# A change to a kernel

A Trainium2 kernel in Tile. Each change is traced through the code before it is run; then its result is given, and at the end why.

## The inputs

The reference program's inputs, by name, type and shape:

~~~text
L0_attn_x: float32 [1, 4096, 256]
L0_attn_Wq: float32 [256, 256]
L0_attn_bq: float32 [256]
L0_attn_Wk: float32 [256, 256]
L0_attn_bk: float32 [256]
L0_attn_Wv: float32 [256, 256]
L0_attn_bv: float32 [256]
L0_attn_Wo: float32 [256, 256]
L0_attn_bo: float32 [256]
L0_attn_dp_w1: float32 [256, 128]
L0_attn_dp_b1: float32 [128]
L0_attn_ln_g: float32 [128]
L0_attn_ln_b: float32 [128]
L0_attn_dp_w2: float32 [128, 1]
L0_attn_dp_b2: float32 [1]
L0_attn_g_w1: float32 [1, 16]
L0_attn_g_b1: float32 [16]
L0_attn_g_w2: float32 [16, 1]
L0_attn_g_b2: float32 [1]
L0_ffn_w_shared_in: float32 [256, 512]
L0_ffn_w_shared_out: float32 [256, 256]
L0_ffn_w1_shared: float32 [256, 512]
L0_ffn_w2: float32 [8, 256, 256]
L0_ffn_w_gate: float32 [256, 8]
L0_ffn_gate_bias: float32 [8]
L0_c: float32 [1, 256]
L0_wmod: float32 [256, 1536]
L1_attn_Wq: float32 [256, 256]
L1_attn_Wk: float32 [256, 256]
L1_attn_Wv: float32 [256, 256]
L1_attn_Wb: float32 [256, 4]
L1_attn_Wgamma: float32 [256, 4]
L1_attn_rot_logit: float32 [4]
L1_attn_conv_q: float32 [256, 4]
L1_attn_conv_k: float32 [256, 4]
L1_attn_conv_v: float32 [256, 4]
L1_attn_o_norm_w: float32 [64]
L1_attn_Wo: float32 [256, 256]
L1_attn_frac_conv_w: float32 [4, 256, 2]
L1_attn_frac_gate_w: float32 [256, 1]
L1_attn_frac_gate_b: float32 [1]
L1_attn_mixer_norm_w: float32 [256]
L1_ffn_weight_q: int8 [256, 256]
L1_ffn_weight_scale: float32 [256]
L1_ffn_bias: float32 [256]
L1_c: float32 [1, 256]
L1_wmod: float32 [256, 1536]
~~~

## The kernel

This version passes the check below. Parts that the changes do not touch are left out, as marked.

~~~python
from contextlib import ExitStack
import concourse.bass as bass
import concourse.tile as tile
from concourse import mybir
from concourse._compat import with_exitstack
F32 = mybir.dt.float32
BF16 = mybir.dt.bfloat16
I8 = mybir.dt.int8
I32 = mybir.dt.int32
AF = mybir.ActivationFunctionType
ALU = mybir.AluOpType
AX = mybir.AxisListType
PSUM = bass.MemoryType.PSUM
P = 128
S = 4096
C = 256
NT = S // P
NB = S // 512
MASKED = -1e30
LN_EPS = 1e-5
ROUND = 12582912.0
K_ID = 0
K_ONE = K_ID + P
K_RANK = K_ONE + 1
K_N = K_RANK + 8
C_QK = 0
C_KQ = C_QK + P
C_N = C_KQ + P
D_INC = 0
D_NM0 = D_INC + P
D_NM0T = D_NM0 + P
D_MT = D_NM0T + P
D_CH = D_MT + 4 * P
D_N = D_CH + 4
def _constants():
    import numpy as np
    i = np.arange(P)
    a, b = i[:, None], i[None, :]
    chunk = (a // 32) == (b // 32)
    def level(s):
        return ((a >> (s + 1)) == (b >> (s + 1))) & (((a >> s) & 1) == 1) & (((b >> s) & 1) == 0)
    k = np.zeros((P, K_N), np.float32)
    k[:, K_ID : K_ID + P] = np.eye(P)
    k[:, K_ONE] = (i % 32) == 16
    k[:, K_RANK : K_RANK + 8] = 8 - np.arange(8)
    causal = np.zeros((P, C_N), np.float32)
    causal[:, C_QK : C_QK + P] = np.where(b > a, MASKED, 0.0)
    causal[:, C_KQ : C_KQ + P] = np.where(a > b, MASKED, 0.0)
    delta = np.zeros((P, D_N), np.float32)
    delta[:, D_INC : D_INC + P] = chunk & (a <= b)
# ... lines 51 to 60 left out
class _Net:
    def __init__(self, ctx, tc, a, out):
        self.ctx, self.tc, self.nc, self.a, self.out = ctx, tc, tc.nc, a, out
        self.n = 0
    def t(self, pool, shape, tag, dt=F32, bufs=None):
        self.n += 1
        more = {} if bufs is None else {"bufs": bufs}
        return pool.tile(shape, dt, tag=tag, name=f"{tag}_{self.n}", **more)
    def rows(self, pool, vec, n, tag):
        t = self.t(pool, [P, n], tag)
        self.nc.sync.dma_start(out=t, in_=vec.partition_broadcast(P))
        return t
    def cols(self, pool, vec, n, tag):
        t = self.t(pool, [P, n], tag)
        self.nc.sync.dma_start(out=t, in_=vec.rearrange("(k p) -> p k", p=P))
        return t
    def weight(self, pool, w, n, tag):
        t = self.t(pool, [P, 2, n], tag)
        self.nc.sync.dma_start(out=t, in_=w.rearrange("(k p) n -> p k n", p=P))
        return t
    def power(self, pool, src, n, tag):
        r = self.t(pool, [P, n], tag)
        self.nc.gpsimd.tensor_tensor(r, src, self.mhalf[:, 0:n], ALU.pow)
        return r
    def normed(self, pool, srcs, width, tag):
        nc = self.nc
        st = self.t(pool, [P, 4, 6], tag + "st")
        mv = self.t(pool, [P, 4, 2], tag + "mv")
        for s in range(4):
            nc.vector.bn_stats(st[:, s, :], srcs[s])
            nc.vector.bn_aggr(mv[:, s, :], st[:, s, :])
        ve = self.t(pool, [P, 4], tag + "ve")
        nc.vector.tensor_scalar(ve, mv[:, :, 1], LN_EPS, None, ALU.add)
        rs = self.power(pool, ve, 4, tag + "rs")
        xn = self.t(pool, [P, 4, width], tag + "xn")
        for s in range(4):
            nc.vector.tensor_scalar(
                xn[:, s, :], srcs[s], mv[:, s, 0:1], rs[:, s : s + 1], ALU.subtract, ALU.mult
            )
        return xn
    def transposed(self, psum, tag, src, outs, scale, bias):
        nc = self.nc
        for k in range(2):
            ps = self.t(psum, [P, 512], tag)
            for s in range(4):
                nc.tensor.transpose(
                    ps[:, s * P : (s + 1) * P], src[:, s, k * P : (k + 1) * P], self.ident
                )
            nc.scalar.activation(
                outs[k], ps, AF.Identity, bias=bias[:, k : k + 1], scale=scale[:, k : k + 1]
            )
    def setup(self):
        nc, a = self.nc, self.a
        self.const = cp = self.ctx.enter_context(self.tc.tile_pool(name="const", bufs=1))
        self.k = self.t(cp, [P, K_N], "k")
        nc.sync.dma_start(out=self.k, in_=a["const_k"])
        self.ident = self.k[:, K_ID : K_ID + P]
        self.identb = self.t(cp, [P, P], "identb", BF16)
# ... lines 119 to 121 left out
        with self.tc.tile_pool(name="modw", bufs=2) as wp, self.tc.tile_pool(
            name="modp", bufs=2, space=PSUM
        ) as pp:
            self.mods = [self.modulation(i, wp, pp) for i in range(2)]
    def modulation(self, layer, wp, pp):
        nc, cp = self.nc, self.const
        cvec, wmod = self.a[f"L{layer}_c"], self.a[f"L{layer}_wmod"]
# ... lines 129 to 136 left out
        ps = self.t(pp, [P, 8], "pc")
# ... lines 138 to 147 left out
        col = self.t(cp, [P, 8], f"col{layer}")
        nc.vector.tensor_copy(col, ps)
        for n, name in ((2, "ca"), (6, "cb")):
            nc.vector.tensor_scalar(col[:, n : n + 2], col[:, n : n + 2], 1.0, None, ALU.add)
        m["sa"], m["ca"], m["sb"], m["cb"] = (col[:, 2 * n : 2 * n + 2] for n in range(4))
        for part, name in ((2, "ga"), (5, "gb"), (3, "sbr"), (4, "cbr")):
            if layer == 0 and part in (3, 4):
                continue
            pr = self.t(pp, [P, C], "pr")
# ... lines 157 to 163 left out
            elif name == "cbr":
                nc.vector.tensor_scalar(row, pr, 1.0, None, ALU.add)
            else:
                g = self.t(wp, [P, C], "g")
                nc.vector.tensor_copy(g, pr)
                sign = self.t(wp, [P, C], "sign")
                nc.vector.tensor_scalar(sign, g, 0.0, 2.0, ALU.is_ge, ALU.mult)
                nc.vector.tensor_scalar(sign, sign, -1.0, None, ALU.add)
                ng = self.t(wp, [P, C], "ng")
                nc.vector.tensor_scalar(ng, g, -1.0, 0.25, ALU.mult, ALU.max)
                nc.vector.tensor_tensor(ng, ng, g, ALU.max)
                nc.vector.tensor_tensor(row, sign, ng, ALU.mult)
            m[name] = row
        return m
    def attention(self):
        nc, tc, a = self.nc, self.tc, self.a
        ap_ = self.ctx_attn
        self.hT = self.t(ap_, [P, 2, S], "hT")
        self.gate = self.t(ap_, [P, NT], "gate")
        self.attn_inputs()
        wp = ap_
        self.wqk = []
        for name in ("q", "k"):
            raw = self.weight(wp, a[f"L0_attn_W{name}"], C, "wraw")
            pad = self.t(wp, [P, 2, 4, P], "wpad" + name)
            nc.gpsimd.memset(pad, 0.0)
            for k in range(2):
                nc.gpsimd.tensor_copy(
                    pad[:, k].rearrange("p g (h d) -> p (g h) d", d=32)[:, :, 0:16],
                    raw[:, k, :].rearrange("p (e d) -> p e d", d=16),
                )
            bias = self.t(wp, [P, 4], "bpad" + name)
            nc.vector.memset(bias, 0.0)
            bsrc = a[f"L0_attn_b{name}"].rearrange("(g h d) -> h d g", h=4, d=16)
            for h in range(4):
                nc.sync.dma_start(out=bias[32 * h : 32 * h + 16, :], in_=bsrc[h])
            if name == "q":
                nc.vector.tensor_scalar(bias, bias, 0.25, None, ALU.mult)
            else:
                nc.vector.tensor_tensor(
                    bias, bias, self.k[:, K_ONE : K_ONE + 1].to_broadcast([P, 4]), ALU.add
                )
            self.wqk.append((pad, bias))
        self.wv = self.weight(wp, a["L0_attn_Wv"], C, "wv")
        self.bv = self.rows(wp, a["L0_attn_bv"], C, "bv")
        causal = self.t(wp, [P, C_N], "causal", BF16)
        nc.gpsimd.dma_start(out=causal, in_=a["const_causal"])
        self.qkb = causal[:, C_QK : C_QK + P]
        self.kqb = causal[:, C_KQ : C_KQ + P]
        self.mpads = [self.t(wp, [P, 4, P], f"mpad{i}") for i in range(2)]
        for m in self.mpads:
            nc.gpsimd.memset(m, 0.0)
        self.vbufs = [self.t(wp, [P, NT, 4, 32], f"vbuf{i}") for i in range(2)]
        for v in self.vbufs:
            nc.gpsimd.memset(v, 1.0)
        with ExitStack() as c:
            e = c.enter_context
            self.kqp = e(tc.tile_pool(name="kq", bufs=2))
            self.pexp = e(tc.tile_pool(name="pexp", bufs=4))
            self.small = e(tc.tile_pool(name="asmall", bufs=2))
            self.ps_e = e(tc.tile_pool(name="ps_e", bufs=2, space=PSUM))
            self.ps_m = e(tc.tile_pool(name="ps_m", bufs=2, space=PSUM))
            self.ps_o = e(tc.tile_pool(name="ps_o", bufs=1, space=PSUM))
            self.ps_x = e(tc.tile_pool(name="ps_x", bufs=1, space=PSUM))
            self.kq = {}
            for _ in self.project(0):
                pass
            for _ in self.maxima(0, 0):
                pass
            steps = [(g, T) for g in range(4) for T in range(NB)]
            nxt = None
            for i, (g, T) in enumerate(steps):
                side = []
                if g < 3 and T >= 4:
                    if T == 4:
                        nxt = self.project(g + 1)
                    side += [nxt] * 6
                main = self.weighted(g, T)
                n_main = 4 * (T + 1) + 1
                if i + 1 < len(steps):
                    g2, T2 = steps[i + 1]
                    side += [self.maxima(g2, T2)] * (4 * (T2 + 1) + 1)
                done = 0
                for j in range(n_main):
                    next(main, None)
                    upto = (j + 1) * len(side) // n_main
                    for u in side[done:upto]:
                        next(u, None)
                    done = upto
                for u in [main, *side]:
                    if u is not nxt:
                        for _ in u:
                            pass
                if T == NB - 1 and nxt is not None:
                    for _ in nxt:
                        pass
    def attn_inputs(self):
        nc, tc, a = self.nc, self.tc, self.a
        m = self.mods[0]
        with tc.tile_pool(name="aw", bufs=1) as wp, tc.tile_pool(name="ain", bufs=3) as ip, tc.tile_pool(
            name="aps", bufs=8, space=PSUM
        ) as pp:
            w1 = self.weight(wp, a["L0_attn_dp_w1"], P, "w1")
            b1 = self.rows(wp, a["L0_attn_dp_b1"], P, "b1")
            lng = self.cols(wp, a["L0_attn_ln_g"], 1, "lng")
            lnb = self.cols(wp, a["L0_attn_ln_b"], 1, "lnb")
            w2 = self.t(wp, [P, 1], "w2")
            nc.sync.dma_start(out=w2, in_=a["L0_attn_dp_w2"])
            w2b = self.t(wp, [P, 16], "w2b")
            nc.vector.tensor_copy(w2b, w2.to_broadcast([P, 16]))
            gw1 = self.t(wp, [16, 1], "gw1")
            nc.sync.dma_start(out=gw1, in_=a["L0_attn_g_w1"].rearrange("o j -> j o"))
            gb1 = self.t(wp, [16, 1], "gb1")
            nc.sync.dma_start(out=gb1, in_=a["L0_attn_g_b1"].rearrange("(j o) -> j o", o=1))
            db2 = self.t(wp, [16, 1], "db2")
            nc.sync.dma_start(out=db2, in_=a["L0_attn_dp_b2"].partition_broadcast(16))
            gw2 = self.t(wp, [16, 1], "gw2")
            nc.sync.dma_start(out=gw2, in_=a["L0_attn_g_w2"])
            gb2 = self.rows(wp, a["L0_attn_g_b2"], 1, "gb2")
            gbias = self.t(wp, [16, 1], "gbias")
            nc.vector.tensor_tensor(gbias, db2, gw1, ALU.mult)
            nc.vector.tensor_tensor(gbias, gbias, gb1, ALU.add)
            glog = self.t(wp, [P, NT], "glog")
            xs = a["L0_attn_x"].rearrange("o (n p) c -> p (o n) c", p=P)
            for b in range(NB):
                x4 = self.t(ip, [P, 4, C], "x4")
                nc.sync.dma_start(out=x4, in_=xs[:, 4 * b : 4 * b + 4, :])
                xn = self.normed(ip, [x4[:, s, :] for s in range(4)], C, "a")
                cols = slice(512 * b, 512 * (b + 1))
                self.transposed(
                    pp, "ps", xn, [self.hT[:, k, cols] for k in range(2)], m["ca"], m["sa"]
                )
                ph = self.t(pp, [P, 4, P], "ps")
                for s in range(4):
                    for k in range(2):
                        nc.tensor.matmul(
                            ph[:, s, :],
                            self.hT[:, k, 512 * b + s * P : 512 * b + (s + 1) * P],
                            w1[:, k, :],
                            start=(k == 0),
                            stop=(k == 1),
                        )
                hd = self.t(ip, [P, 4, P], "hd")
                nc.vector.tensor_tensor(hd, ph, b1.unsqueeze(1).to_broadcast([P, 4, P]), ALU.add)
                hn = self.normed(ip, [hd[:, s, :] for s in range(4)], P, "d")
                pt = self.t(pp, [P, 512], "ps")
                for s in range(4):
                    nc.tensor.transpose(pt[:, s * P : (s + 1) * P], hn[:, s, :], self.ident)
                gel = self.t(ip, [P, 512], "gel")
                nc.scalar.activation(gel, pt, AF.Gelu, bias=lnb, scale=lng)
                pd = self.t(pp, [16, 512], "ps")
                nc.tensor.matmul(pd, w2b, gel, start=True, stop=True)
                g16 = self.t(ip, [16, 512], "g16")
                nc.scalar.activation(g16, pd, AF.Gelu, bias=gbias, scale=gw1)
                pg = self.t(pp, [P, 4], "ps")
                for s in range(4):
                    nc.tensor.matmul(
                        pg[:, s : s + 1], g16[:, s * P : (s + 1) * P], gw2, start=True, stop=True
                    )
                nc.vector.tensor_copy(glog[:, 4 * b : 4 * b + 4], pg)
            nc.scalar.activation(self.gate, glog, AF.Tanh, bias=gb2)
    def project(self, g):
        nc = self.nc
        kt = self.t(self.kqp, [P, S], "kt")
        qt = self.t(self.kqp, [P, S], "qt")
        v = self.vbufs[g % 2]
        self.kq[g] = (kt, qt, v)
        for b in range(NB):
            cols = slice(512 * b, 512 * (b + 1))
            for dst, (w, bias), scale in ((kt, self.wqk[1], 1.0), (qt, self.wqk[0], 0.25)):
                ps = self.t(self.ps_x, [P, 512], "x")
                for k in range(2):
                    nc.tensor.matmul(
                        ps, w[:, k, g, :], self.hT[:, k, cols], start=(k == 0), stop=(k == 1)
                    )
                nc.vector.tensor_scalar(
                    dst[:, cols], ps, scale, bias[:, g : g + 1], ALU.mult, ALU.add
                )
                yield
            ps = self.t(self.ps_x, [P, 4, 64], "x")
            for s in range(4):
                for k in range(2):
                    nc.tensor.matmul(
                        ps[:, s, :],
                        self.hT[:, k, 512 * b + s * P : 512 * b + (s + 1) * P],
                        self.wv[:, k, 64 * g : 64 * (g + 1)],
                        start=(k == 0),
                        stop=(k == 1),
                    )
            vt = self.t(self.small, [P, 4, 64], "vt")
            nc.vector.tensor_tensor(
                vt,
                ps,
                self.bv[:, 64 * g : 64 * (g + 1)].unsqueeze(1).to_broadcast([P, 4, 64]),
                ALU.add,
            )
            for s in range(4):
                n = 4 * b + s
                nc.gpsimd.tensor_scalar(
                    v[:, n, :, 0:16],
                    vt[:, s, :].rearrange("p (h d) -> p h d", d=16),
                    self.gate[:, n : n + 1],
                    1.0,
                    ALU.mult,
                    ALU.mult,
                )
            yield
    def maxima(self, g, T):
        nc = self.nc
        kt, qt, _ = self.kq[g]
        mx = self.t(self.small, [P, 4, 4, NB], "mx")
        for s in range(4):
            i = 4 * T + s
            for ch in range(T + 1):
                w = 512 if ch < T else P * (s + 1)
                for h in range(4):
                    rows = slice(32 * h, 32 * h + 17)
                    ps = self.t(self.ps_m, [P, 512], "m")
                    nc.tensor.matmul(
                        ps[:, 0:w],
                        qt[rows, i * P : (i + 1) * P],
                        kt[rows, 512 * ch : 512 * ch + w],
                        start=True,
                        stop=(ch < T),
                    )
                    if ch == T:
                        nc.tensor.matmul(
                            ps[:, w - P : w], self.identb, self.qkb, start=False, stop=True
                        )
                    nc.vector.tensor_reduce(mx[:, s, h, ch : ch + 1], ps[:, 0:w], AX.X, ALU.max)
                yield
        pad = self.mpads[T % 2]
        nc.vector.tensor_reduce(
            pad.rearrange("p s (h w) -> p s h w", w=32)[:, :, :, 16],
            mx[:, :, :, 0 : T + 1],
            AX.X,
            ALU.max,
            negate=True,
        )
        ps = self.t(self.ps_x, [P, 512], "x")
        for s in range(4):
            nc.tensor.transpose(ps[:, s * P : (s + 1) * P], pad[:, s, :], self.ident)
        cols = slice(512 * T, 512 * (T + 1))
        nc.vector.tensor_tensor(qt[:, cols], ps, qt[:, cols], ALU.add)
        yield
    def weighted(self, g, T):
        nc = self.nc
        kt, qt, v = self.kq[g]
        po = self.t(self.ps_o, [P, 512], "o")
        last = 4 * T + 3
        def times_values(j, off, es):
            for h in range(4):
                nc.tensor.matmul(
                    po[32 * h : 32 * h + 32, off:512],
                    v[:, j, h, :],
                    es[h // 2][:, h % 2, off:512],
                    start=(j == 0),
                    stop=(j == last),
                )
        before = None
        for j in range(last + 1):
            r = j - 4 * T
            off = max(0, P * r)
            es = []
            for pair in range(2):
                ps = self.t(self.ps_e, [P, 2, 512], "e")
                for hh in range(2):
                    h = 2 * pair + hh
                    rows = slice(32 * h, 32 * h + 17)
                    nc.tensor.matmul(
                        ps[:, hh, off:512],
                        kt[rows, j * P : (j + 1) * P],
                        qt[rows, 512 * T + off : 512 * (T + 1)],
                        start=True,
                        stop=(r < 0),
                    )
                if r >= 0:
                    for hh in range(2):
                        nc.tensor.matmul(
                            ps[:, hh, off : off + P], self.identb, self.kqb, start=False, stop=True
                        )
                e = self.t(self.pexp, [P, 2, 512], "e")
                nc.scalar.activation(e[:, :, off:512], ps[:, :, off:512], AF.Exp)
                es.append(e)
            if before is not None:
                times_values(*before)
            before = (j, off, es)
            yield
        times_values(*before)
        ot = self.t(self.small, [P, 512], "ot")
        nc.scalar.copy(ot, po)
        ps = self.t(self.ps_x, [P, 4, 4, 32], "x")
        for s in range(4):
            nc.tensor.transpose(ps[:, s].rearrange("p h d -> p (h d)"), ot[:, s * P : (s + 1) * P], self.ident)
        rec = self.t(self.small, [P, 4, 4], "rec")
        nc.vector.reciprocal(rec, ps[:, :, :, 16])
        nc.vector.tensor_tensor(
            self.o[:, 4 * T : 4 * T + 4, 64 * g : 64 * (g + 1)].rearrange("p s (h d) -> p s h d", d=16),
            ps[:, :, :, 0:16],
            rec.unsqueeze(3).to_broadcast([P, 4, 4, 16]),
            ALU.mult,
        )
        yield
    def mixture(self):
        nc, tc, a = self.nc, self.tc, self.a
        m = self.mods[0]
        with ExitStack() as c:
            e = c.enter_context
            wp = e(tc.tile_pool(name="mw", bufs=1))
            sp = e(tc.tile_pool(name="ms", bufs=2))
            pp = e(tc.tile_pool(name="mp", bufs=8, space=PSUM))
            wo = self.weight(wp, a["L0_attn_Wo"], C, "wo")
            bo = self.rows(wp, a["L0_attn_bo"], C, "bo")
            w_in = [
                self.weight(wp, a["L0_ffn_w_shared_in"], 512, "wsi"),
                self.weight(wp, a["L0_ffn_w1_shared"], 512, "w1s"),
            ]
            wso = self.weight(wp, a["L0_ffn_w_shared_out"], C, "wso")
            w2 = self.t(wp, [P, 2, 8, C], "w2")
            for k in range(2):
                nc.sync.dma_start(
                    out=w2[:, k], in_=a["L0_ffn_w2"][:, k * P : (k + 1) * P, :].rearrange("e p c -> p e c")
                )
            wg = self.weight(wp, a["L0_ffn_w_gate"], 8, "wg")
            gbias = self.rows(wp, a["L0_ffn_gate_bias"], 8, "gbias")
            rank = self.k[:, K_RANK : K_RANK + 8].unsqueeze(1).to_broadcast([P, 4, 8])
            def wide(t):
                return t.unsqueeze(2).to_broadcast([P, 4, 8])
            for b in range(NB):
                x4 = self.x[:, 4 * b : 4 * b + 4, :]
# ... lines 494 to 613 left out
    def layer1(self):
        nc, tc, a = self.nc, self.tc, self.a
        m = self.mods[1]
        with ExitStack() as c:
            e = c.enter_context
            self.wp = wp = e(tc.tile_pool(name="lw", bufs=1))
            self.sp = e(tc.tile_pool(name="ls", bufs=2))
            self.pp = e(tc.tile_pool(name="lp", bufs=5, space=PSUM))
            self.pscan = e(tc.tile_pool(name="lscan", bufs=1, space=PSUM))
# ... lines 623 to 626 left out
            for b in range(NB):
# ... lines 628 to 631 left out
                self.quantised(b, x4)
    def layer1_weights(self):
        nc, a, wp = self.nc, self.a, self.wp
        m = self.mods[1]
# ... lines 636 to 641 left out
        for src, lo, hi in (("Wb", 0, 4), ("Wgamma", 4, 8), ("frac_gate_w", 8, 9)):
# ... lines 643 to 681 left out
        for half in range(2):
# ... lines 683 to 706 left out
        nc.vector.tensor_tensor(w["bgo"], w["bgo"], m["gb"], ALU.mult)
    def layer1_block(self, b, x4, prev):
        nc, w, m = self.nc, self.w, self.mods[1]
        xn = self.normed(self.sp, [x4[:, s, :] for s in range(4)], C, "n")
        hT = self.t(self.sp, [P, 2, 8 + 512], "hT")
# ... lines 712 to 716 left out
            nc.gpsimd.tensor_copy(hT[:, :, 0:8], prev["hT"][:, :, 512:520])
# ... lines 718 to 749 left out
    def delta_tile(self, s, blk, x, state):
        nc, w, sp, pp = self.nc, self.w, self.sp, self.pp
# ... lines 752 to 765 left out
        for ch in range(2):
# ... lines 767 to 776 left out
        qk = self.t(sp, [P, 2, 4, 64], "qk")
# ... lines 778 to 831 left out
        for pair in range(2):
# ... lines 833 to 848 left out
        LT = self.t(sp, [P, 4, P], "LT")
        M = self.t(sp, [P, 4, P], "M")
        U = self.t(sp, [P, 4, P], "U")
        A = self.t(sp, [P, 4, P], "A")
        eye = self.ident.unsqueeze(1).to_broadcast([P, 4, P])
        def mask(at, cnt=2):
            return w["masks"][:, at : at + P].unsqueeze(1).to_broadcast([P, cnt, P])
        for par in range(2):
# ... lines 857 to 877 left out
        for lev in range(1, 5):
            LM = self.t(sp, [P, 4, P], "LM")
# ... lines 880 to 883 left out
            X = self.t(sp, [P, 4, P], "X")
# ... lines 885 to 890 left out
            if lev < 4:
# ... lines 892 to 896 left out
                M = M2
            U = U2
        ps = self.t(pp, [P, 4, P], "p")
# ... lines 900 to 956 left out
        qs = self.t(sp, [P, 4, 64], "qs")
# ... lines 958 to 961 left out
        po = self.t(pp, [P, 4, 64], "p")
# ... lines 963 to 974 left out
        ps = self.t(pp, [P, 2, P], "p")
# ... lines 976 to 981 left out
        ps = self.t(pp, [P, C], "p")
# ... lines 983 to 986 left out
        return state
    def quantised(self, b, x4):
        nc, w, sp, pp, m = self.nc, self.w, self.sp, self.pp, self.mods[1]
        y = self.normed(sp, [x4[:, s, :] for s in range(4)], C, "n")
# ... lines 991 to 993 left out
        nc.vector.tensor_reduce(am, y, AX.X, ALU.max, apply_absolute_value=True)
# ... lines 995 to 1013 left out
        for half in range(2):
# ... lines 1015 to 1036 left out
def two_layers(ctx: ExitStack, tc: tile.TileContext, a: dict, out: bass.AP):
    net = _Net(ctx, tc, a, out)
    net.setup()
    with tc.tile_pool(name="heads", bufs=1) as hp:
        net.o = net.t(hp, [P, NT, C], "o")
        with tc.tile_pool(name="attn", bufs=1) as ap_:
            net.ctx_attn = ap_
            net.attention()
        xp = ctx.enter_context(tc.tile_pool(name="x", bufs=1, side="right"))
        net.x = net.t(xp, [P, NT, C], "x")
        net.mixture()
    net.layer1()
_OUTS = [((1, S, C), "float32")]
def kernel(**inputs):
# ... lines 1051 to 1056 left out
    for name, v in given.items():
# ... lines 1058 to 1061 left out
        args[name] = nc.dram_tensor(
# ... lines 1063 to 1065 left out
    out = nc.dram_tensor("out_0_dram", shape, mybir.dt.from_np(_np.dtype(dtype)), kind="ExternalOutput").ap()
# ... lines 1067 to 1071 left out
~~~

## The check

Each version is built for the chip and then run in the instruction-level simulator with its race detector on. The run must end, and the outputs must be finite and agree with the reference within bounds. A version can fail by a data race, a semaphore race, a deadlock, NaN or inf, wrong values, a read of memory that it has not written, or a refusal by the build. The simulator fills memory that was never written with NaN and refuses most reads of bytes that still belong to an earlier tile. Tile gives a tile its slot at its first write; tiles of one tag take their slots in the order in which the code first writes them, while other ready work may be reordered; a deadlock over slots is found when the kernel is built.

## Change 1, to the kernel above

~~~diff
--- before.py
+++ after.py
@@ -4,6 +4,7 @@
 from concourse import mybir
 from concourse._compat import with_exitstack
 F32 = mybir.dt.float32
+F32R = mybir.dt.float32r
 BF16 = mybir.dt.bfloat16
 I8 = mybir.dt.int8
 I32 = mybir.dt.int32
@@ -18,6 +19,8 @@
 NB = S // 512
 MASKED = -1e30
 LN_EPS = 1e-5
+V_N = 16 * 17 + 15
+HIGH = -4096
 ROUND = 12582912.0
 K_ID = 0
 K_ONE = K_ID + P
@@ -178,71 +181,50 @@
     def attention(self):
         nc, tc, a = self.nc, self.tc, self.a
         ap_ = self.ctx_attn
-        self.hT = self.t(ap_, [P, 2, S], "hT")
-        self.gate = self.t(ap_, [P, NT], "gate")
+        self.vall = self.t(ap_, [P, NT, V_N], "vall")
+        self.kts = [[self.t(ap_, [P, S], f"kt{i}{p}", F32R) for p in range(2)] for i in range(2)]
+        for pair in self.kts:
+            for kt in pair:
+                nc.gpsimd.memset(kt.bitcast(F32), 1.0)
+        nc.gpsimd.memset(self.vall, 1.0)
+        dp = self.ctx.enter_context(tc.tile_pool(name="halves", bufs=1, space=bass.MemoryType.DRAM))
+        self.kd = self.t(dp, [3 * C, S], "kd")
+        self.qd = self.t(dp, [3 * C, S], "qd")
         self.attn_inputs()
         wp = ap_
-        self.wqk = []
-        for name in ("q", "k"):
-            raw = self.weight(wp, a[f"L0_attn_W{name}"], C, "wraw")
-            pad = self.t(wp, [P, 2, 4, P], "wpad" + name)
-            nc.gpsimd.memset(pad, 0.0)
-            for k in range(2):
-                nc.gpsimd.tensor_copy(
-                    pad[:, k].rearrange("p g (h d) -> p (g h) d", d=32)[:, :, 0:16],
-                    raw[:, k, :].rearrange("p (e d) -> p e d", d=16),
-                )
-            bias = self.t(wp, [P, 4], "bpad" + name)
-            nc.vector.memset(bias, 0.0)
-            bsrc = a[f"L0_attn_b{name}"].rearrange("(g h d) -> h d g", h=4, d=16)
-            for h in range(4):
-                nc.sync.dma_start(out=bias[32 * h : 32 * h + 16, :], in_=bsrc[h])
-            if name == "q":
-                nc.vector.tensor_scalar(bias, bias, 0.25, None, ALU.mult)
-            else:
-                nc.vector.tensor_tensor(
-                    bias, bias, self.k[:, K_ONE : K_ONE + 1].to_broadcast([P, 4]), ALU.add
-                )
-            self.wqk.append((pad, bias))
-        self.wv = self.weight(wp, a["L0_attn_Wv"], C, "wv")
-        self.bv = self.rows(wp, a["L0_attn_bv"], C, "bv")
-        causal = self.t(wp, [P, C_N], "causal", BF16)
-        nc.gpsimd.dma_start(out=causal, in_=a["const_causal"])
-        self.qkb = causal[:, C_QK : C_QK + P]
-        self.kqb = causal[:, C_KQ : C_KQ + P]
-        self.mpads = [self.t(wp, [P, 4, P], f"mpad{i}") for i in range(2)]
-        for m in self.mpads:
-            nc.gpsimd.memset(m, 0.0)
-        self.vbufs = [self.t(wp, [P, NT, 4, 32], f"vbuf{i}") for i in range(2)]
-        for v in self.vbufs:
-            nc.gpsimd.memset(v, 1.0)
+        causal = self.t(wp, [P, P], "causal", BF16)
+        nc.gpsimd.dma_start(out=causal, in_=a["const_causal"][:, C_QK : C_QK + P])
+        self.mask4 = self.t(wp, [P, 4, P], "mask4", BF16)
+        nc.vector.tensor_copy(self.mask4, causal.unsqueeze(1).to_broadcast([P, 4, P]))
+        self.mxs = [self.t(wp, [P, 4, 4, 2 + NB], f"mx{i}") for i in range(2)]
+        for m in self.mxs:
+            nc.gpsimd.memset(m, MASKED)
         with ExitStack() as c:
             e = c.enter_context
-            self.kqp = e(tc.tile_pool(name="kq", bufs=2))
-            self.pexp = e(tc.tile_pool(name="pexp", bufs=4))
+            self.qp = e(tc.tile_pool(name="q", bufs=3))
+            self.pexp = e(tc.tile_pool(name="pexp", bufs=10))
             self.small = e(tc.tile_pool(name="asmall", bufs=2))
-            self.ps_e = e(tc.tile_pool(name="ps_e", bufs=2, space=PSUM))
+            self.ps_e = e(tc.tile_pool(name="ps_e", bufs=3, space=PSUM))
             self.ps_m = e(tc.tile_pool(name="ps_m", bufs=2, space=PSUM))
             self.ps_o = e(tc.tile_pool(name="ps_o", bufs=1, space=PSUM))
-            self.ps_x = e(tc.tile_pool(name="ps_x", bufs=1, space=PSUM))
-            self.kq = {}
-            for _ in self.project(0):
-                pass
+            steps = [(g, T) for g in range(4) for T in range(NB)]
+            self.q = {}
+            self.load_keys(1)
+            self.load_queries(*steps[0])
+            self.load_queries(*steps[1])
             for _ in self.maxima(0, 0):
                 pass
-            steps = [(g, T) for g in range(4) for T in range(NB)]
-            nxt = None
             for i, (g, T) in enumerate(steps):
+                if i + 2 < len(steps):
+                    self.load_queries(*steps[i + 2])
+                if T == 1 and 1 <= g < 3:
+                    self.load_keys(g + 1)
+                main = self.weighted(g, T)
+                n_main = 8 * (T + 1) + 1
                 side = []
-                if g < 3 and T >= 4:
-                    if T == 4:
-                        nxt = self.project(g + 1)
-                    side += [nxt] * 6
-                main = self.weighted(g, T)
-                n_main = 4 * (T + 1) + 1
                 if i + 1 < len(steps):
                     g2, T2 = steps[i + 1]
-                    side += [self.maxima(g2, T2)] * (4 * (T2 + 1) + 1)
+                    side = [self.maxima(g2, T2)] * (8 * T2 + 7)
                 done = 0
                 for j in range(n_main):
                     next(main, None)
@@ -251,16 +233,32 @@
                         next(u, None)
                     done = upto
                 for u in [main, *side]:
-                    if u is not nxt:
-                        for _ in u:
-                            pass
-                if T == NB - 1 and nxt is not None:
-                    for _ in nxt:
+                    for _ in u:
                         pass
+    def load_keys(self, g, b=None):
+        cols = slice(0, S) if b is None else slice(512 * b, 512 * (b + 1))
+        for h in range(4):
+            pair, par = divmod(h, 2)
+            r = 48 * (4 * g + h)
+            self.nc.sync.dma_start(
+                out=self.kts[g % 2][pair][64 * par : 64 * par + 48, cols].bitcast(F32),
+                in_=self.kd[r : r + 48, cols],
+            )
+    def load_queries(self, g, T):
+        cols = slice(512 * T, 512 * (T + 1))
+        qs = [self.t(self.qp, [P, 512], f"q{pair}", F32R) for pair in range(2)]
+        for h in range(4):
+            pair, par = divmod(h, 2)
+            r = 48 * (4 * g + h)
+            self.nc.sync.dma_start(
+                out=qs[pair][64 * par : 64 * par + 48, :].bitcast(F32), in_=self.qd[r : r + 48, cols]
+            )
+        self.q[g, T] = qs
     def attn_inputs(self):
         nc, tc, a = self.nc, self.tc, self.a
         m = self.mods[0]
-        with tc.tile_pool(name="aw", bufs=1) as wp, tc.tile_pool(name="ain", bufs=3) as ip, tc.tile_pool(
+        gate = self.t(self.ctx_attn, [P, NT], "gate")
+        with tc.tile_pool(name="aw", bufs=1) as wp, tc.tile_pool(name="ain", bufs=2) as ip, tc.tile_pool(
             name="aps", bufs=8, space=PSUM
         ) as pp:
             w1 = self.weight(wp, a["L0_attn_dp_w1"], P, "w1")
@@ -284,24 +282,59 @@
             nc.vector.tensor_tensor(gbias, db2, gw1, ALU.mult)
             nc.vector.tensor_tensor(gbias, gbias, gb1, ALU.add)
             glog = self.t(wp, [P, NT], "glog")
+            wq, wk, wv = (self.weight(wp, a[f"L0_attn_W{n}"], C, f"w{n}") for n in "qkv")
+            bq, bk = (self.cols(wp, a[f"L0_attn_b{n}"], 2, f"b{n}") for n in "qk")
+            nc.vector.tensor_scalar(bq, bq, 0.25, None, ALU.mult)
+            bv = self.rows(wp, a["L0_attn_bv"], C, "bv")
             xs = a["L0_attn_x"].rearrange("o (n p) c -> p (o n) c", p=P)
             for b in range(NB):
                 x4 = self.t(ip, [P, 4, C], "x4")
                 nc.sync.dma_start(out=x4, in_=xs[:, 4 * b : 4 * b + 4, :])
                 xn = self.normed(ip, [x4[:, s, :] for s in range(4)], C, "a")
                 cols = slice(512 * b, 512 * (b + 1))
-                self.transposed(
-                    pp, "ps", xn, [self.hT[:, k, cols] for k in range(2)], m["ca"], m["sa"]
-                )
+                hT = self.t(ip, [P, 2, 512], "hT")
+                self.transposed(pp, "ps", xn, [hT[:, k, :] for k in range(2)], m["ca"], m["sa"])
+                for dst, w, bias, scale, kinds in (
+                    (self.kd, wk, bk, 1.0, ((0, 0), (1, 1), (2, 0))),
+                    (self.qd, wq, bq, 0.25, ((0, 0), (1, 0), (2, 1))),
+                ):
+                    for ch in range(2):
+                        ps = self.t(pp, [P, 512], "ps")
+                        for k in range(2):
+                            nc.tensor.matmul(
+                                ps, w[:, k, ch * P : (ch + 1) * P], hT[:, k, :], start=(k == 0), stop=(k == 1)
+                            )
+                        full = self.t(ip, [P, 512], "full")
+                        nc.scalar.activation(full, ps, AF.Identity, bias=bias[:, ch : ch + 1], scale=scale)
+                        half = self.t(ip, [P, 2, 512], "half", bufs=3)
+                        nc.vector.tensor_scalar(
+                            half[:, 0, :].bitcast(I32), full.bitcast(I32), HIGH, None, ALU.bitwise_and
+                        )
+                        nc.gpsimd.tensor_tensor(half[:, 1, :], full, half[:, 0, :], ALU.subtract)
+                        rows = dst[3 * P * ch : 3 * P * (ch + 1), cols].rearrange("(c i) n -> c i n", i=3)
+                        for i, of in kinds:
+                            nc.sync.dma_start(out=rows[:, i, :], in_=half[:, of, :])
+                self.load_keys(0, b)
+                for s2 in range(2):
+                    ps = self.t(pp, [P, 2, C], "ps")
+                    for s in range(2):
+                        at = (2 * s2 + s) * P
+                        for k in range(2):
+                            nc.tensor.matmul(
+                                ps[:, s, :], hT[:, k, at : at + P], wv[:, k, :], start=(k == 0), stop=(k == 1)
+                            )
+                    for s in range(2):
+                        nc.vector.tensor_tensor(
+                            self.values(4 * b + 2 * s2 + s),
+                            ps[:, s, :].rearrange("p (h d) -> p h d", d=16),
+                            bv.rearrange("p (h d) -> p h d", d=16),
+                            ALU.add,
+                        )
                 ph = self.t(pp, [P, 4, P], "ps")
                 for s in range(4):
                     for k in range(2):
                         nc.tensor.matmul(
-                            ph[:, s, :],
-                            self.hT[:, k, 512 * b + s * P : 512 * b + (s + 1) * P],
-                            w1[:, k, :],
-                            start=(k == 0),
-                            stop=(k == 1),
+                            ph[:, s, :], hT[:, k, s * P : (s + 1) * P], w1[:, k, :], start=(k == 0), stop=(k == 1)
                         )
                 hd = self.t(ip, [P, 4, P], "hd")
                 nc.vector.tensor_tensor(hd, ph, b1.unsqueeze(1).to_broadcast([P, 4, P]), ALU.add)
@@ -321,102 +354,101 @@
                         pg[:, s : s + 1], g16[:, s * P : (s + 1) * P], gw2, start=True, stop=True
                     )
                 nc.vector.tensor_copy(glog[:, 4 * b : 4 * b + 4], pg)
-            nc.scalar.activation(self.gate, glog, AF.Tanh, bias=gb2)
-    def project(self, g):
-        nc = self.nc
-        kt = self.t(self.kqp, [P, S], "kt")
-        qt = self.t(self.kqp, [P, S], "qt")
-        v = self.vbufs[g % 2]
-        self.kq[g] = (kt, qt, v)
-        for b in range(NB):
-            cols = slice(512 * b, 512 * (b + 1))
-            for dst, (w, bias), scale in ((kt, self.wqk[1], 1.0), (qt, self.wqk[0], 0.25)):
-                ps = self.t(self.ps_x, [P, 512], "x")
-                for k in range(2):
-                    nc.tensor.matmul(
-                        ps, w[:, k, g, :], self.hT[:, k, cols], start=(k == 0), stop=(k == 1)
-                    )
-                nc.vector.tensor_scalar(
-                    dst[:, cols], ps, scale, bias[:, g : g + 1], ALU.mult, ALU.add
-                )
-                yield
-            ps = self.t(self.ps_x, [P, 4, 64], "x")
-            for s in range(4):
-                for k in range(2):
-                    nc.tensor.matmul(
-                        ps[:, s, :],
-                        self.hT[:, k, 512 * b + s * P : 512 * b + (s + 1) * P],
-                        self.wv[:, k, 64 * g : 64 * (g + 1)],
-                        start=(k == 0),
-                        stop=(k == 1),
-                    )
-            vt = self.t(self.small, [P, 4, 64], "vt")
-            nc.vector.tensor_tensor(
-                vt,
-                ps,
-                self.bv[:, 64 * g : 64 * (g + 1)].unsqueeze(1).to_broadcast([P, 4, 64]),
-                ALU.add,
-            )
-            for s in range(4):
-                n = 4 * b + s
-                nc.gpsimd.tensor_scalar(
-                    v[:, n, :, 0:16],
-                    vt[:, s, :].rearrange("p (h d) -> p h d", d=16),
-                    self.gate[:, n : n + 1],
-                    1.0,
-                    ALU.mult,
-                    ALU.mult,
-                )
-            yield
+            nc.scalar.activation(gate, glog, AF.Tanh, bias=gb2)
+            for n in range(NT):
+                v = self.values(n)
+                nc.gpsimd.tensor_scalar(v, v, gate[:, n : n + 1], 1.0, ALU.mult, ALU.mult)
+    def values(self, n):
+        return self.vall[:, n, 0 : 16 * 17].rearrange("p (h d) -> p h d", d=17)[:, :, 0:16]
     def maxima(self, g, T):
         nc = self.nc
-        kt, qt, _ = self.kq[g]
-        mx = self.t(self.small, [P, 4, 4, NB], "mx")
+        kts, qs = self.kts[g % 2], self.q[g, T]
+        mx = self.mxs[T % 2]
+        def logits(ps, pair, s, at, lo, w, masked=False):
+            for par in range(2):
+                rows = slice(64 * par, 64 * par + 48)
+                nc.tensor.matmul(
+                    ps[:, par, at : at + w],
+                    qs[pair][rows, s * P : (s + 1) * P],
+                    kts[pair][rows, lo : lo + w],
+                    start=not masked,
+                    stop=True,
+                    skip_group_check=masked,
+                )
+        def largest(ps, pair, s, at, w, col):
+            nc.vector.tensor_reduce(mx[:, 2 * pair : 2 * pair + 2, s, col], ps[:, :, at : at + w], AX.X, ALU.max)
+        for pair in range(2):
+            ps = self.t(self.ps_m, [P, 2, 512], "m")
+            for par in range(2):
+                nc.tensor.matmul(
+                    ps[:, par, :],
+                    self.identb,
+                    self.mask4.rearrange("p s k -> p (s k)"),
+                    start=True,
+                    stop=True,
+                    skip_group_check=True,
+                )
+            for s in range(4):
+                logits(ps, pair, s, P * s, 512 * T + P * s, P, masked=True)
+            nc.vector.tensor_reduce(
+                mx[:, 2 * pair : 2 * pair + 2, :, 0],
+                ps.rearrange("p h (s k) -> p h s k", k=P),
+                AX.X,
+                ALU.max,
+            )
+            yield
+            for group in ((1, 3), (2,)):
+                ps = self.t(self.ps_m, [P, 2, 512], "m")
+                at = 0
+                for s in group:
+                    logits(ps, pair, s, at, 512 * T, P * s)
+                    at += P * s
+                at = 0
+                for s in group:
+                    largest(ps, pair, s, at, P * s, 1)
+                    at += P * s
+                yield
+            for s in range(4):
+                for ch in range(T):
+                    ps = self.t(self.ps_m, [P, 2, 512], "m")
+                    logits(ps, pair, s, 0, 512 * ch, 512)
+                    largest(ps, pair, s, 0, 512, 2 + ch)
+                    yield
+        nm = self.t(self.small, [P, 4, 4], "nm")
+        nc.vector.tensor_reduce(nm, mx[:, :, :, 0 : 2 + T], AX.X, ALU.max, negate=True)
+        pad = self.t(self.small, [P, 4, 4, 2], "pad")
+        hi = pad[:, :, :, 0].rearrange("p s h -> p h s")
+        nc.vector.tensor_scalar(hi.bitcast(I32), nm.bitcast(I32), HIGH, None, ALU.bitwise_and)
+        nc.vector.tensor_tensor(pad[:, :, :, 1].rearrange("p s h -> p h s"), nm, hi, ALU.subtract)
+        ps = self.t(self.ps_m, [P, 2, 512], "m")
         for s in range(4):
-            i = 4 * T + s
-            for ch in range(T + 1):
-                w = 512 if ch < T else P * (s + 1)
-                for h in range(4):
-                    rows = slice(32 * h, 32 * h + 17)
-                    ps = self.t(self.ps_m, [P, 512], "m")
-                    nc.tensor.matmul(
-                        ps[:, 0:w],
-                        qt[rows, i * P : (i + 1) * P],
-                        kt[rows, 512 * ch : 512 * ch + w],
-                        start=True,
-                        stop=(ch < T),
-                    )
-                    if ch == T:
-                        nc.tensor.matmul(
-                            ps[:, w - P : w], self.identb, self.qkb, start=False, stop=True
-                        )
-                    nc.vector.tensor_reduce(mx[:, s, h, ch : ch + 1], ps[:, 0:w], AX.X, ALU.max)
-                yield
-        pad = self.mpads[T % 2]
-        nc.vector.tensor_reduce(
-            pad.rearrange("p s (h w) -> p s h w", w=32)[:, :, :, 16],
-            mx[:, :, :, 0 : T + 1],
-            AX.X,
-            ALU.max,
-            negate=True,
-        )
-        ps = self.t(self.ps_x, [P, 512], "x")
-        for s in range(4):
-            nc.tensor.transpose(ps[:, s * P : (s + 1) * P], pad[:, s, :], self.ident)
-        cols = slice(512 * T, 512 * (T + 1))
-        nc.vector.tensor_tensor(qt[:, cols], ps, qt[:, cols], ALU.add)
+            nc.tensor.matmul(
+                ps[0:8, 0, s * P : (s + 1) * P],
+                pad[:, s].rearrange("p h z -> p (h z)"),
+                self.ident,
+                start=True,
+                stop=True,
+            )
+        rows = self.t(self.small, [8, 512], "mrow")
+        nc.scalar.copy(rows, ps[0:8, 0, :])
+        for h in range(4):
+            pair, par = divmod(h, 2)
+            nc.sync.dma_start(
+                out=qs[pair][64 * par + 48 : 64 * par + 50, :].bitcast(F32), in_=rows[2 * h : 2 * h + 2, :]
+            )
         yield
     def weighted(self, g, T):
         nc = self.nc
-        kt, qt, v = self.kq[g]
+        kts, qs = self.kts[g % 2], self.q.pop((g, T))
         po = self.t(self.ps_o, [P, 512], "o")
         last = 4 * T + 3
         def times_values(j, off, es):
             for h in range(4):
+                at = 17 * (4 * g + h)
                 nc.tensor.matmul(
                     po[32 * h : 32 * h + 32, off:512],
-                    v[:, j, h, :],
-                    es[h // 2][:, h % 2, off:512],
+                    self.vall[:, j, at : at + 32],
+                    es[h][:, off:512],
                     start=(j == 0),
                     stop=(j == last),
                 )
@@ -426,40 +458,48 @@
             off = max(0, P * r)
             es = []
             for pair in range(2):
-                ps = self.t(self.ps_e, [P, 2, 512], "e")
-                for hh in range(2):
-                    h = 2 * pair + hh
-                    rows = slice(32 * h, 32 * h + 17)
+                pss = []
+                for par in range(2):
+                    rows = slice(64 * par, 64 * par + 50)
+                    ps = self.t(self.ps_e, [P, 512], "e")
                     nc.tensor.matmul(
-                        ps[:, hh, off:512],
-                        kt[rows, j * P : (j + 1) * P],
-                        qt[rows, 512 * T + off : 512 * (T + 1)],
+                        ps[:, off:512],
+                        kts[pair][rows, j * P : (j + 1) * P],
+                        qs[pair][rows, off:512],
                         start=True,
-                        stop=(r < 0),
+                        stop=True,
                     )
-                if r >= 0:
-                    for hh in range(2):
-                        nc.tensor.matmul(
-                            ps[:, hh, off : off + P], self.identb, self.kqb, start=False, stop=True
+                    pss.append(ps)
+                for ps in pss:
+                    e = self.t(self.pexp, [P, 512], "e")
+                    nc.scalar.activation(e[:, off:512], ps[:, off:512], AF.Exp)
+                    if r >= 0:
+                        nc.gpsimd.affine_select(
+                            e[:, off : off + P],
+                            e[:, off : off + P],
+                            pattern=[[1, P]],
+                            compare_op=ALU.is_ge,
+                            fill=0.0,
+                            base=0,
+                            channel_multiplier=-1,
                         )
-                e = self.t(self.pexp, [P, 2, 512], "e")
-                nc.scalar.activation(e[:, :, off:512], ps[:, :, off:512], AF.Exp)
-                es.append(e)
-            if before is not None:
-                times_values(*before)
+                    es.append(e)
+                if pair == 1 and before is not None:
+                    times_values(*before)
+                yield
             before = (j, off, es)
-            yield
         times_values(*before)
         ot = self.t(self.small, [P, 512], "ot")
         nc.scalar.copy(ot, po)
-        ps = self.t(self.ps_x, [P, 4, 4, 32], "x")
+        ps = self.t(self.ps_m, [P, 2, 512], "m")
+        pt = ps[:, 0, :].rearrange("p (s h d) -> p s h d", h=4, d=32)
         for s in range(4):
-            nc.tensor.transpose(ps[:, s].rearrange("p h d -> p (h d)"), ot[:, s * P : (s + 1) * P], self.ident)
+            nc.tensor.transpose(pt[:, s].rearrange("p h d -> p (h d)"), ot[:, s * P : (s + 1) * P], self.ident)
         rec = self.t(self.small, [P, 4, 4], "rec")
-        nc.vector.reciprocal(rec, ps[:, :, :, 16])
+        nc.vector.reciprocal(rec, pt[:, :, :, 16])
         nc.vector.tensor_tensor(
             self.o[:, 4 * T : 4 * T + 4, 64 * g : 64 * (g + 1)].rearrange("p s (h d) -> p s h d", d=16),
-            ps[:, :, :, 0:16],
+            pt[:, :, :, 0:16],
             rec.unsqueeze(3).to_broadcast([P, 4, 4, 16]),
             ALU.mult,
         )
~~~

### Trace

1. The diff, hunk by hunk.
- Constants: adds `F32R`, `V_N` = 16·17+15 = 287, `HIGH` = -4096.
- `attention`: `hT`, padded weights, `mpads`, `vbufs` go. New are `vall` [P,32,287], four `kts` [P,4096] F32R, DRAM tiles `kd`/`qd` [768,4096], `mask4` and `mxs` [P,4,4,10]. Pools become `q` (bufs 3), `pexp` 10, `ps_e` 3, `ps_m` 2, `ps_o` 1. Loop counts change.
- `load_keys`, `load_queries`: DMAs of 48 rows to partitions 0 and 64.
- `attn_inputs`: `ain` bufs 2, local `hT`, projections split into hi/lo halves and stored to `kd`/`qd`, values written into `vall`, gate multiply on GpSimd.
- `project` is removed, and with it the tags `kt`, `qt`, `vt` and pool `ps_x`.
- `maxima`: tag `m` is now [P,2,512], a mask matmul comes first, and negated maxima go by DMA into rows 48:50 and 112:114 of the query tiles.
- `weighted`: 50-row logits, one-bank `e` tiles, `affine_select` after Exp, final transposes in an `m` tile.

2. PSUM banks. `ps_e` takes 3×1, `ps_m` 2×2 and `ps_o` 1, which is 8 of 8. `aps` is closed before these open. Its [P,2,C] tile is 2 KiB, one bank.

3. SBUF during `attn_inputs`, bytes per partition.
- `o` 32768, `vall` 36736, `kts` 65536, `gate` 128, `causal` 256, `mask4` 1024, `mxs` 1280: 137728.
- `ain`, one buffer: `x4` 4096, `axn` 4096, `hT` 4096, `full` 2048, `hd`, `dxn`, `gel`, `g16` 2048 each, giving 22528. Two buffers are 45056, and `half` adds 3×4096 = 12288, giving 57344, plus about 0.7 KiB of statistics.
- `aw`: `w1` 1024, `b1` 512, three weights 6144, `bv` 1024, about 9.2 KiB with the small tiles.
- The sum is about 205200. `const` adds `k` 548, `identb` 256 and modulation rows of 1024 each; the code names six, about 7 KiB, but lines of `setup` and `modulation` are left out.
- The total is near 212300 against about 212992 usable. It is tight, and the exact figure cannot be formed from the printed lines.
- The main phase needs `q` 12288, `pexp` 20480 and `asmall` about 8600, less than `ain` plus `aw`.

4. Split layout. `rows[:, i, :]` puts channel c, part i at row 384·ch + 3c + i. Head h of group g has channels 16(4g+h) onward, so rows 48(4g+h) to +48, matching `r`. Key parts are (hi, lo, hi) and query parts (hi, hi, lo), so the contraction is kh·qh + kl·qh + kh·ql, and only lo·lo is dropped. `HIGH` clears 12 mantissa bits, so the dropped term is about 2^-22 relative.

5. Are key tiles reloaded too early or read too early? `load_keys(0, b)` follows the stores of block b. `load_keys(1)` follows all of `attn_inputs`. `load_keys(2)` at g=1, T=1 overwrites `kts[0]`, last read by `weighted(0,7)`, and `maxima(2,0)` comes at step (1,7). `load_keys(3)` at (2,1) is the same pattern. Rows 48:50 and 112:114 keep the memset 1.0, which multiplies the two maxima rows.

6. Query slots. Before step i, tiles i and i+1 are live. Tile i+2 takes the slot of i-1, whose last reader `weighted` is finished. `maxima` reads rows 0:48 and 64:112 only, and its last DMAs write rows 48:50 and 112:114 before `weighted` reads 50 rows from partitions 0 and 64.

7. Is `mx` stale anywhere? Column 0 is written for all s. Column 1 is written for s = 1, 2, 3, and s=0 keeps `MASKED` for ever. Columns 2..1+T are rewritten each call and only `0 : 2 + T` is read. Yields number 2(3+4T)+1 = 8T+7, and `weighted` yields 2(4T+4)+1, both matching.

8. Diagonal tile flags. The mask matmul with `start=True` writes all 512 columns of bank `par`, setting the bits, and the `start=False` logits add onto it. The two `par` row tiles write different banks. In group (1,3), s=1 writes columns 0:128, then s=3 starts at 128:512. The Trainium skill, "PSUM — Partial Sum Buffer", states that a first matmul clears bits and not data, so columns 0:128 survive for `largest`.

9. Is DMA into `.bitcast(F32)` of an F32R tile, then a matmul reading it as F32R, legal? The view avoids the cast that would need GpSimd. Whether the build demands a rounded producer, the Trainium skill does not say. It stays an open risk of refusal.

10. Values. `at` for the last head is 17·15 = 255, and 255+32 = 287 fits. Column at+16 holds 1.0 for the denominator, since `values` touches 16 of every 17. Output rows 17:32 are finite and unused.

11. The causal mask moved. The old code added `kqb` (-1e30 where key > query) before Exp through `matmul(ps[:, hh, off : off + P], self.identb, self.kqb, ...)`. Now `activation(e[:, off:512], ps[:, off:512], AF.Exp)` runs on unmasked logits, and `affine_select` follows. It keeps n − p ≥ 0, that is query ≥ key, and fills 0 elsewhere, which is the right triangle.

12. Can that Exp overflow? The subtracted maximum covers only causal keys. At T=0, j=0, query 0 has the single key 0, so the argument for key p is logit(0,p) − logit(0,0), unbounded above. Exp in fp32 overflows past about 88. If that happens, `e` holds inf until `affine_select` replaces it: the final output is clean, but an inf appears on the way. The logit size depends on inputs that are not printed. The passing code computes exact maxima in a separate pass, and the change keeps about 22 bits through a three-way split; both suggest large logits. With normed inputs and weights of 1/√fan-in scale, logits would be a few units and nothing overflows. With larger weights, 16 heads × 32 diagonal blocks give many chances.

13. Slots `e` and `pexp`. Each `ps` is freed by its Exp. `es` of j-1 (4 tiles) and of j (4 tiles) are live together, 8 of 10, and `times_values` frees them after pair 1. `m` tiles are each consumed before the next yield, so no cycle forms. `po` waits on the copy to `ot` of the previous step, which precedes it in code.

14. Weighing. No fault is certain on the printed lines. First in time would be a build refusal, from the SBUF total under 1 KiB from the limit or from the F32R operands, and neither is shown. Next is the unmasked Exp on diagonal blocks, the riskiest new access: its result is closed for the output by `affine_select(... fill=0.0)`, and it fails only if a future logit exceeds the causal maximum by 88 and the intermediate inf is flagged. Layout, slots, banks and flags all close. The forecast is a pass, held with modest confidence.

Verdict before the run: it passes the check (chance of passing: 50 in 100).

### Result

The version produced NaN or inf.

~~~text
NonfiniteError: dt.float32@e_369_1553_set:[[512, 128], [1, 512]]_acted has 43 nonfinite elements, 0.06561279296875%
~~~

## Trying a fix

Step 12 found this. The 43 values (0.0656% of 128×512) are infs that `AF.Exp` wrote into an `e` tile, before `affine_select` could act. A repair must bound the diagonal logits before Exp; a cap of 80 there leaves causal arguments, near or below zero, alone.

~~~diff
--- before.py
+++ after.py
@@ -472,4 +472,8 @@
                     pss.append(ps)
                 for ps in pss:
+                    if r >= 0:
+                        nc.vector.tensor_scalar(
+                            ps[:, off : off + P], ps[:, off : off + P], 80.0, None, ALU.min
+                        )
                     e = self.t(self.pexp, [P, 512], "e")
                     nc.scalar.activation(e[:, off:512], ps[:, off:512], AF.Exp)
~~~

Only columns `off : off + P` hold non-causal keys, so capping them keeps every Exp finite, and `affine_select` still zeroes them. The cap writes fp32 PSUM in place, between the matmul and Exp, and needs no tile, slot or SBUF. The remaining risk is a later fault that the early stop hid, such as accuracy of the split logits or a race around the reloaded key tiles. A pass is likelier than not. Chance of passing: 80 in 100.

The patched version passed the check.

The pass confirms that bounding the diagonal logits suffices. It cures the overflow: Exp no longer forms the value that `affine_select` discards. The message says "nonfinite elements"; that they were infs is inferred. The patch keeps the change's masking after Exp; Exp on each diagonal block now also waits for a VectorE cap. The patched version was not run on a chip.

## Why change 1 failed

The rule that decides the case comes from the message and the check: a nonfinite activation result fails at once, even where a later `affine_select` would fill it.

The original kernel was protected by the `self.kqb` matmul, which added -1e30 to future keys before Exp.

On a chip (not run), `fill=0.0` would likely overwrite exactly those elements before `times_values` reads them, so likely only the checker objects.

The trace in hindsight. Steps 11 and 12 hold and found the mechanism; step 14 discounted it: "it fails only if a future logit exceeds the causal maximum by 88 and the intermediate inf is flagged".

The second condition held: the check lists NaN or inf as a failure, and the message shows that this applies to an intermediate result. `affine_select` therefore closed nothing for the check.

For the first condition, step 12 left open a mild case: "logits would be a few units and nothing overflows". The same step noted contrary evidence in the printed code: a separate exact pass for the maxima and a three-way split keeping about 22 bits. The original also masked before Exp. That evidence should have put NaN or inf first.

The two build risks, SBUF space (step 3) and F32R operands (step 9), did not occur, since the run reached the simulator. The patched version leaves both as they were and passes.

To carry over. When a change moves a mask from before Exp to after it, check whether the subtracted maximum covers every element that Exp reads. If it covers only unmasked keys, the masked ones can overflow, and a later fill does not satisfy a check that rejects intermediate inf.
